# A change to a kernel

A Trainium2 kernel in raw Bass. Each change is traced through the code before it is run; then its result is given, and at the end why.

## The inputs

From the reference program:

~~~python
kernel_name = 'mk_flamingo_gated_d2_seqx_r8_1c8099'
~~~

The reference program's inputs, by name, type and shape:

~~~text
x: float32 [8, 128, 128]
ctx_1024: float32 [8, 128, 128]
mask_BxS2_bf0: bool [8, 128]
g_xattn: float32 [2]
g_ffn: float32 [2]
L0_xattn_Wq: float32 [128, 1024]
L0_xattn_Wk: float32 [128, 1024]
L0_xattn_Wv: float32 [128, 1024]
L0_xattn_Wo: float32 [1024, 128]
L0_xattn_bo: float32 [128]
L0_ffn_gate_w: float32 [12, 128]
L0_ffn_expert_bias: float32 [12]
L0_ffn_w1: float32 [8, 256, 128]
L0_ffn_w2: float32 [8, 128, 256]
L1_xattn_Wq: float32 [128, 128]
L1_xattn_bq: float32 [128]
L1_xattn_Wk: float32 [128, 128]
L1_xattn_bk: float32 [128]
L1_xattn_Wv: float32 [128, 128]
L1_xattn_bv: float32 [128]
L1_xattn_Wo: float32 [128, 128]
L1_xattn_bo: float32 [128]
L1_ffn_router_w: float32 [128, 8]
L1_ffn_router_b: float32 [8]
L1_ffn_routed_w1: float32 [8, 128, 64]
L1_ffn_routed_w3: float32 [8, 128, 64]
L1_ffn_routed_w2: float32 [8, 64, 128]
L1_ffn_shared_w1: float32 [2, 128, 64]
L1_ffn_shared_w3: float32 [2, 128, 64]
L1_ffn_shared_w2: float32 [2, 64, 128]
~~~

## The kernel

This version passes the check below. Parts that the changes do not touch are left out, as marked.

~~~python
import math
from contextlib import ExitStack
import numpy as np
import concourse.bass as bass
from concourse import mybir
F32 = mybir.dt.float32
F32R = mybir.dt.float32r
BF16 = mybir.dt.bfloat16
U8 = mybir.dt.uint8
ALU = mybir.AluOpType
ACT = mybir.ActivationFunctionType
X = mybir.AxisListType.X
P = 128
B = 8
T = B * P
HALF = T // 2
# ... lines 17 to 35 left out
def ring_order():
    uses = [("k", 0, 0), ("k", 0, 1), ("t", 0, 0), ("v", 0, 0), ("q", 0, 0), ("q", 0, 1), ("v", 0, 1)]
    for u in range(UNITS):
        s = u // 2 + 1
        if s < STEPS:
            uses += ([("k", s, 0), ("q", s, 0), ("k", s, 1)] if u % 2 == 0 else
                     [("q", s, 1), ("v", s, 0), ("v", s, 1)])
        uses += {4: [("t", 0, 1)], 12: [("t", 1, 0)], 13: [("l", 0, 0)], 14: [("k1", 0), ("k1", 1)],
                 15: [("v1", 0), ("v1", 1)]}.get(u, [])
# ... lines 45 to 56 stand in the diff
        if pair1(n) < C1 - 1:
            uses.append(("b", n))
        uses += {2: [("l", 1, 1)], 4: [("g", 1)]}.get(n, [])
# ... lines 60 to 68 stand in the diff
def build(nc, x, ctxT, mask, g_x, g_f, w0, wo0, bo0, gw0, gb0, f0w1, f0w2,
          wqk1, bqk1, wv1, bv1, wo1, bo1, gw1, gb1, f1w13, f1w2,
          ident, causal, k_rows, zeros, pairs, rev0, rev1, out):
    with ExitStack() as ctx:
        def sb(name, shape, dt=F32):
            return ctx.enter_context(nc.sbuf_tensor(name, shape, dt))
        def sem(name):
            return ctx.enter_context(nc.semaphore(name))
        x_sb = sb("x_sb", [P, B, P])
# ... lines 78 to 96 left out
        xn = sb("xn", [P, B, P])
        xnT = sb("xnT", [P, HALF])
        xnT_hi = sb("xnT_hi", [P, T], F32R)
        xnT_lo = sb("xnT_lo", [P, T], F32R)
# ... lines 101 to 110 left out
        q1s = arena_r[:, 0:4 * T].rearrange("p (i t) -> p i t", i=4)
# ... lines 112 to 134 left out
        q1_hi = sb("q1_hi", [P, HALF], F32R)
        q1_lo = sb("q1_lo", [P, HALF], F32R)
# ... lines 137 to 145 left out
        gate0 = sb("gate0", [P, B, E0])
        gate1 = sb("gate1", [P, HB, 2, 32])
        wzero = sb("wzero", [P, B])
        gateT = q1_hi
# ... lines 150 to 156 left out
        f1_r = sb("f1_r", [P, 2, 2 * C1 * P], F32R)
        f1_hi, f1_lo = f1_r[:, 0], f1_r[:, 1]
        k1_hi, k1_lo = f1_r[:, 0, 0:T], f1_r[:, 1, 0:T]
# ... lines 160 to 168 stand in the diff
            return slice(HB * h, HB * (h + 1))
        def batch(b):
            return slice(P * b, P * (b + 1))
# ... lines 172 to 175 left out
        def area(*name):
            return MB if name in SPARE else SLOT[AREA[name] % 3]
        in_x = [sem("in_x0"), sem("in_x1")]
        in_ctx = [sem("in_ctx0"), sem("in_ctx1")]
        in_id, in_mask, in_misc, in_r0, in_f0, in_f0w2, in_wo, in_w1, in_wv1, in_r1, in_f1, in_f1w2 = (
            sem(n) for n in ("in_id", "in_mask", "in_misc", "in_r0", "in_f0", "in_f0w2", "in_wo", "in_w1", "in_wv1",
                             "in_r1", "in_f1", "in_f1w2"))
        in_rows = sem("in_rows")
        in_w0 = [sem("in_w0a"), sem("in_w0b")]
        consts, ctx_hi, ctx_lo, mask_done, tanh_done, bog_done, bqk_done = (
            sem(n) for n in ("consts", "ctx_hi", "ctx_lo", "mask_done", "tanh_done", "bog_done", "bqk_done"))
        w_first = sem("w_first")
        w_hi, w_lo, f0_his, f0_los, f1_his, f1_los, w1_his, w1_los = (
            sem(n) for n in ("w_hi", "w_lo", "f0_his", "f0_los", "f1_his", "f1_los", "w1_his", "w1_los"))
        full = [sem("full0"), sem("full1")]
        logit_in = sem("logit_in")
        q_ready, k_ready, v_ready = sem("q_ready"), sem("k_ready"), sem("v_ready")
        scores, masked, maxed, shifted, turned, expd, o_full, o_sum, o_done = (
            sem(n) for n in ("scores", "masked", "maxed", "shifted", "turned", "expd", "o_full", "o_sum", "o_done"))
        stat, rstds, normed_, hi_, lo_, flat_, biased, res = (
            sem(n) for n in ("stat", "rstd", "xn", "xhi", "xlo", "xflat", "biased", "res"))
        diff, ediff, gated = ([sem(f"{n}{i}") for i in range(2)] for n in ("diff", "ediff", "gated"))
        h_full, hid_done, y_full, added = (sem(n) for n in ("h_full", "hid_done", "y_full", "added"))
        k1_his, k1_los, v1_done, v1_clear, v1_pad, k_moved = (
# ... lines 200 to 208 stand in the diff
        gate_clear = sem("gate_clear")
        gate_hi, gate_lo, pairs_done, in_pairs = sem("gate_hi"), sem("gate_lo"), sem("pairs_done"), sem("in_pairs")
        h1_full, silu1, up1, y1_full = (sem(n) for n in ("h1_full", "silu1", "up1", "y1_full"))
        fin, stored = sem("fin"), sem("stored")
        order = {e: [sem(f"{e}_order"), 0] for e in ("dve", "pool")}
        def link(eng, name, ins):
# ... lines 215 to 217 left out
            eng.wait_ge(c[0], c[1])
        def ring(name):
            return MB[:, USE[name] % 2, :]
        def wait_full(eng, name):
            eng.wait_ge(full[USE[name] % 2], USE[name] // 2 + 1)
        def ring_read(kind, a, b=0):
            return {"k": (k_ready, 2 * a + b + 1), "q": (q_ready, 2 * a + b + 1), "v": (v_ready, 2 * a + b + 1),
                    "t": (lo_, nth(a, b)), "l": (logit_in, nth(a, b)),
# ... lines 226 to 232 stand in the diff
        def wait_area(eng, *name):
            if name in SPARE:
                for r in range(2):
                    wait_full(eng, ("a", SPARE.index(name), r))
            else:
# ... lines 238 to 246 stand in the diff
            def spread(dst, src, n, s):
                sp.dma_start(dst, src.rearrange("(a t) -> a t", a=1).to_broadcast([P, n])).then_inc(s, 16)
            xt = x.rearrange("b t d -> t b d")
            sp.dma_start(x_sb[:, seqs(0), :], xt[:, seqs(0), :]).then_inc(in_x[0], 16)
            sp.dma_start(w0_raw[:, 0], w0[0]).then_inc(in_w0[0], 16)
            sp.dma_start(id_sb[:], ident).then_inc(in_id, 16)
            sp.dma_start(causal_sb[:], causal).then_inc(in_mask, 16)
            spread(mask_u8[:], mask, T, in_mask)
            sp.dma_start(x_sb[:, seqs(1), :], xt[:, seqs(1), :]).then_inc(in_x[1], 16)
            sp.dma_start(ctx_f[:, half(1)], ctxT[:, half(1)]).then_inc(in_ctx[1], 16)
            sp.dma_start(w0_raw[:, 1], w0[1]).then_inc(in_w0[1], 16)
            sp.dma_start(k_rows_sb[:], k_rows).then_inc(in_rows, 16)
# ... lines 259 to 262 left out
            for g in range(2, G):
                sp.wait_ge(*((w_first, 2) if g == 2 else (w_lo, 2)))
                sp.dma_start(w0_raw[:, g % 2], w0[g]).then_inc(in_w0[g % 2], 16)
            sp.dma_start(wo_sb[:], wo0.rearrange("c p n -> p c n")).then_inc(in_wo, 16)
            sp.dma_start(gw_sb[0][:], gw0).then_inc(in_r0, 16)
            spread(gb_sb[0][:], gb0, E0, in_r0)
            spread(rev_sb[0][:], rev0, E0, in_r0)
            sp.dma_start(ew_raw[:].rearrange("p (e n) -> p e n", e=E0F), f0w1.rearrange("e p n -> p e n")
                         ).then_inc(in_f0, 16)
            sp.dma_start(f0_w2[:].rearrange("p e c n -> p e (c n)"), f0w2.rearrange("e p n -> p e n")
                         ).then_inc(in_f0w2, 16)
            sp.dma_start(w1_raw[:], wqk1).then_inc(in_w1, 16)
            sp.dma_start(bqk_raw[:], bqk1).then_inc(in_w1, 16)
            sp.dma_start(wv1_sb[:], wv1).then_inc(in_wv1, 16)
            spread(bv1_sb[:], bv1, P, in_wv1)
            sp.dma_start(wo1_sb[:], wo1).then_inc(in_wv1, 16)
            sp.dma_start(gw_sb[1][:], gw1).then_inc(in_r1, 16)
            spread(gb_sb[1][:], gb1, E1, in_r1)
            spread(rev_sb[1][:], rev1, E1, in_r1)
            def send_heads(dram, c, src, sent):
                sp.dma_start(dram.rearrange("i (j r) t -> (i j) r t", j=4)[:, DH1 * c:DH1 * (c + 1), :], src.bitcast(F32)
                             ).then_inc(sent, 16)
            def place_heads(dst, dram, moved):
# ... lines 286 to 293 stand in the diff
            sp.wait_ge(k1_los, 2)
            for c, src in enumerate((k1_hi, k1_lo, k1_hi)):
                send_heads(k_dram, c, src, k_sent)
            sp.wait_ge(k_sent, 48)
            place_heads(k1s, k_dram, k_moved)
            sp.wait_ge(f0_los, 4)
            sp.dma_start(ew_raw[:, 0:2 * P * C1].rearrange("p (e n) -> p e n", e=C1), f1w13.rearrange("e p n -> p e n")
                         ).then_inc(in_f1, 16)
# ... lines 302 to 316 stand in the diff
                sp.dma_start(ot[:, 2 * k:2 * k + 2, :], xn[:, 2 * k:2 * k + 2, :]).then_inc(stored, 16)
            sp.wait_ge(stored, 64)
        @block.gpsimd
        def _(pool):
# ... lines 321 to 330 left out
            def split_w0(gr, part):
                sl = slice(0, 512) if part == 0 else slice(512, 768)
# ... lines 333 to 354 left out
            def normalise1(b):
                pool.wait_ge(o_sum1, 3 * (b + 1))
                g.tensor_tensor(oT1[:, batch(b)], o_sb[:, b % 2, 0:P], R1[:, b % 2], ALU.mult).then_inc(o_done1, 1)
# ... lines 358 to 363 left out
            g.memset(k1_lo.bitcast(F32), 0.0).then_inc(row_made, 1)
# ... lines 365 to 373 left out
            hooks = {0: [lambda: split_w0(2, 0), lambda: split_w0(2, 1)],
# ... lines 375 to 388 left out
            hooks = {0: [lambda: add_bias(2, 1)], 4: [lambda: split_f1(0), lambda: split_f1(1)],
# ... lines 390 to 400 left out
        def _(act):
            sc = nc.scalar
            def split_ctx(h):
                act.wait_ge(in_ctx[h], 16)
                sc.activation(ctxT_hi[:, half(h)], ctx_f[:, half(h)], ACT.Copy).then_inc(ctx_hi, 1)
            def split_w0(gr, part):
                sl = slice(0, 512) if part == 0 else slice(512, 768)
                act.wait_ge(in_w0[gr % 2], 16 * (gr // 2 + 1))
                sc.activation(w0_hi[:, gr, sl], w0_raw[:, gr % 2, sl], ACT.Copy).then_inc(w_hi, 1)
            def split_f0(piece):
                sl = slice(512 * piece, 512 * (piece + 1))
                act.wait_ge(in_f0, 16)
                sc.activation(f0_hi[:, sl], ew_raw[:, sl], ACT.Copy).then_inc(f0_his, 1)
            def split_f1(piece):
                sl = slice(320 * piece, 320 * (piece + 1))
                act.wait_ge(in_f1, 16)
                if piece == 0:
                    act.wait_ge(k_sent, 48)
                sc.activation(f1_hi[:, sl], ew_raw[:, sl], ACT.Copy).then_inc(f1_his, 1)
# ... lines 420 to 424 left out
            def xnT_hi_copy(n, h):
                name = ("t", n, h)
                wait_full(act, name)
                sc.activation(xnT_hi[:, half(h)], ring(name), ACT.Copy).then_inc(hi_, 1)
# ... lines 429 to 435 left out
            def keys0(s, p):
# ... lines 437 to 440 left out
                ins = sc.activation(kT[:, s % 2, p, :], ring(name), ACT.Copy)
                ins.then_inc(k_ready, 1)
            def values0(s, w):
# ... lines 444 to 447 left out
                ins = sc.activation(v0[:, s % 2, 2 * w:2 * w + 2, :], ring(name).rearrange("p (b n) -> p b n", b=2),
                                    ACT.Copy)
                ins.then_inc(v_ready, 1)
            def exp0(u, b):
                act.wait_ge(turned, 2 * u + b + 1)
                if u:
                    act.wait_ge(o_full, u)
                sc.activation(PT[:, b], TP[:, b, :].rearrange("p (h q) -> p h q", h=H4), ACT.Exp).then_inc(expd, 1)
            def keys1(h):
# ... lines 457 to 463 stand in the diff
                act.wait_ge(row_made, 1)
                sc.activation(k1_hi, k1_lo.bitcast(F32), ACT.Identity, bias=k_rows_sb[:, 0:1]).then_inc(row_made, 1)
            def queries1(h):
# ... lines 467 to 473 stand in the diff
                act.wait_ge(v1_clear, 16)
                heads = slice(HB * h, HB * (h + 1)), slice(None), slice(DH1 * i, DH1 * (i + 1))
                sc.activation(v1pad[:, :, i].rearrange("p b (j d) -> p b j d", j=4)[:, *heads],
                              v1f[:].rearrange("p b (j d) -> p b j d", j=4)[:, *heads], ACT.Copy).then_inc(v1_pad, 1)
            def silu0(n, c):
                act.wait_ge(h_full, 2 * n + c + 1)
                if n > 1:
# ... lines 481 to 490 stand in the diff
                    wait_full(act, ("o", b - 3))
                elif b == j == 0:
                    act.wait_ge(full[USE["y0", 1, 1] % 2], USE["y0", 1, 1] // 2 + 1)
                ins = sc.activation(PT1[b % 3][:, 2 * j:2 * j + 2], area("t", b, j)[:].rearrange("p j (i q) -> p j i q", i=4),
                                    ACT.Exp)
                ins.then_inc(expd1, 1)
            def copy_outputs(b):
                name = ("o", b)
                wait_full(act, name)
                if b > 1:
                    act.wait_ge(o_done1, b - 1)
                sc.activation(o_sb[:, b % 2], ring(name)[:, 0:2 * P], ACT.Copy).then_inc(o_copied, 1)
            def silu_1(n):
# ... lines 504 to 510 stand in the diff
                wait_full(act, name)
# ... lines 512 to 518 stand in the diff
                sc.activation(sel, sel_raw, ACT.Copy).then_inc(pairs_done, 1)
            act.dma_start(ctx_f[:, half(0)], ctxT[:, half(0)]).then_inc(in_ctx[0], 16)
            split_w0(0, 0)
# ... lines 522 to 525 left out
            xnT_hi_copy(0, 0)
# ... lines 527 to 534 left out
            sc.activation(tanh_g[:], gates_in[:], ACT.Tanh).then_inc(tanh_done, 1)
            hooks = {0: [lambda: split_w0(2, 0), lambda: split_w0(2, 1)], 2: [lambda: split_w0(3, 0), lambda: split_w0(3, 1)],
# ... lines 537 to 539 left out
                     12: [lambda: xnT_hi_copy(1, 0)], 14: [lambda: keys1(0), lambda: keys1(1)]}
            for u in range(UNITS):
# ... lines 542 to 552 left out
                        values0(s, 1)
                for hook in hooks.get(u, ()):
                    hook()
# ... lines 556 to 564 stand in the diff
                for hook in hooks.get(n, ()):
                    hook()
# ... lines 567 to 584 stand in the diff
            copy_outputs(B - 3)
            sc.activation(spare[:], tanh_g[:, 0:1], ACT.Silu)
            copy_outputs(B - 2)
            xnT_hi_copy(3, 0)
            copy_outputs(B - 1)
            hooks = {1: [lambda: gates_hi(0)], 2: [lambda: xnT_hi_copy(3, 1)], 5: [lambda: gates_hi(1)]}
            for n in range(N1):
                silu_1(n)
                for hook in hooks.get(n, ()):
                    hook()
        @block.vector
        def _(dve):
# ... lines 597 to 612 left out
            def xnT_lo_copy(n, h):
                name = ("t", n, h)
                dve.wait_ge(hi_, nth(n, h))
                if n % 2:
                    v.tensor_copy(xnT[:], ring(name)).then_inc(flat_, 1)
                ins = v.tensor_tensor(xnT_lo[:, half(h)], ring(name), xnT_hi[:, half(h)].bitcast(F32), ALU.subtract)
                ins.then_inc(lo_, 1)
# ... lines 620 to 652 left out
            def normalise(u):
# ... lines 654 to 657 left out
                v.transpose(sumT[:], OC[:, 1, 0:P].rearrange("p (c r) -> p c r", r=32)).then_inc(o_sum, 1)
# ... lines 659 to 750 left out
            def split_w1(j):
                sl = slice(P * j, P * (j + 1))
# ... lines 753 to 755 left out
            def keys1(h):
                name = ("k1", h)
                dve.wait_ge(k1_his, h + 1)
                ins = v.scalar_tensor_tensor(k1_lo[:, half(h)], ring(name), bqk[:, 1:2], k1_hi[:, half(h)].bitcast(F32),
                                             ALU.add, ALU.subtract)
                ins.then_inc(k1_los, 1)
            def queries1(h):
                name = ("q1", h)
                dve.wait_ge(q1_his, h + 1)
# ... lines 765 to 770 stand in the diff
                dve.wait_ge(in_wv1, 48)
                ins = v.tensor_tensor(v1f[:, seqs(h), :], by_seq(ring(name)),
                                      bv1_sb[:].unsqueeze(1).to_broadcast([P, HB, P]), ALU.add)
                ins.then_inc(v1_done, 1)
            def max1(b, j):
                wait_area(dve, "s", b, j)
                ins = v.tensor_reduce(NM[:].rearrange("p (j r) -> p j r", r=32)[:, 2 * j:2 * j + 2, 24:28],
                                      area("s", b, j)[:].rearrange("p j (i k) -> p j i k", i=4), X, ALU.max, negate=True)
                ins.then_inc(maxed1, 1)
            def shift1(b):
                name = ("m", b)
                wait_full(dve, name)
                wait_queries(dve, b)
                v.tensor_tensor(q1s[:, :, batch(b)], q1s[:, :, batch(b)].bitcast(F32),
                                ring(name)[:, 0:P].unsqueeze(1).to_broadcast([P, 4, P]), ALU.add).then_inc(shifted1, 1)
            def normalise1(b):
                dve.wait_ge(o_copied, b + 1)
                v.transpose(sumT[:], o_sb[:, b % 2, P:2 * P].rearrange("p (c r) -> p c r", r=32)).then_inc(o_sum1, 1)
                dve.wait_ge(o_sum1, 3 * b + 1)
                v.reciprocal(rsum1[:], sumT[:, :, 0:4]).then_inc(o_sum1, 1)
                dve.wait_ge(o_sum1, 3 * b + 2)
                if b > 1:
                    dve.wait_ge(o_done1, b - 1)
                v.transpose(R1[:, b % 2].rearrange("p (c i d) -> p c i d", c=4, i=4),
                            rsum1[:].unsqueeze(3).to_broadcast([P, 4, 4, DH1])).then_inc(o_sum1, 1)
                if b == B - 1:
                    dve.wait_ge(o_sum1, 3 * (b + 1))
                    dve.wait_ge(o_done1, b)
                    v.tensor_tensor(oT1[:, batch(b)], o_sb[:, b % 2, 0:P], R1[:, b % 2], ALU.mult).then_inc(o_done1, 1)
            def hidden1(n):
                h, c = n // C1, pair1(n)
# ... lines 802 to 808 stand in the diff
                else:
                    ins.then_inc(up1, 1)
                    wait_full(dve, ("b", n))
                    dve.wait_ge(up1, 2 * n + 1)
                    v.tensor_tensor(hid[:, n % 2, 1, :], hid[:, n % 2, 1, :], ring(("b", n)), ALU.mult).then_inc(up1, 1)
            def gates_lo(h):
                dve.wait_ge(gate_hi, h + 1)
                v.tensor_tensor(gateT[32:64, :], ring(("g", h))[32:64, :], gateT[32:64, :].bitcast(F32), ALU.subtract
                                ).then_inc(gate_lo, 1)
# ... lines 818 to 824 stand in the diff
            split_ctx(0)
            normed(0, 0)
            split_w0(1)
            xnT_lo_copy(0, 0)
            make_mask(0)
            hooks = {1: [lambda: split_ctx(1)], 2: [lambda: statistics(0, 1), output_bias], 3: [lambda: normed(0, 1)],
                     4: [lambda: xnT_lo_copy(0, 1)], 5: [lambda: make_mask(1)],
                     10: [lambda: stats_after(1, 0), bias_qk],
                     11: [lambda: split_w1(0), lambda: split_w1(1), lambda: normed(1, 0)],
                     12: [lambda: xnT_lo_copy(1, 0)], 13: [lambda: route_best(0, 0, (0,))],
                     14: [lambda: route_best(0, 0, (1,)), lambda: keys1(0), lambda: keys1(1)],
                     15: [lambda: values1(0), lambda: values1(1), lambda: route_gates(0, 0)]}
            for u in range(UNITS):
# ... lines 838 to 845 left out
                for hook in hooks.get(u, ()):
                    hook()
            normalise(UNITS - 1)
            hooks = {0: [lambda: residual(0, 1, 0)], 1: [lambda: residual(0, 1, 1), lambda: stats_after(1, 1)],
# ... lines 850 to 875 stand in the diff
                    max1(b + 1, 1)
                for hook in mid.get(b, ()):
                    hook()
                normalise1(b - 2)
                for hook in late.get(b, ()):
                    hook()
            normalise1(B - 2)
            xnT_lo_copy(3, 0)
            normalise1(B - 1)
# ... lines 885 to 887 left out
            hooks = {0: [lambda: route_gates(1, 0), lambda: stats_after(3, 1), lambda: gates_lo(0), lambda: normed(3, 1)], 1: [lambda: xnT_lo_copy(3, 1)],
                     2: [lambda: route_best(1, 1)], 3: [lambda: route_gates(1, 1)], 4: [lambda: gates_lo(1)],
                     5: [lambda: finish(0, 0), lambda: finish(0, 1)]}
            for n in range(N1):
                hidden1(n)
                for hook in hooks.get(n, ()):
# ... lines 894 to 897 left out
        def _(pe):
            mm = nc.tensor.matmul
            taken = [0]
            def take(name):
# ... lines 902 to 908 stand in the diff
                ins.then_inc(full[USE[name] % 2], 1)
            def three(out_, w, m, start=True, stop=True):
                mm(out_, w[0], m[0], start=True, stop=False)
                mm(out_, w[0], m[1], start=False, stop=False)
                return mm(out_, w[1], m[0], start=False, stop=True)
            def keep_clock(dst, times):
# ... lines 915 to 923 stand in the diff
                pe.wait_ge(normed_, HB * nth(n, h))
                if n == h == 0:
                    pe.wait_ge(in_id, 16)
                for b in range(HB):
                    ins = nc.tensor.transpose(bank[:, batch(b)], xn[:, HB * h + b, :], id_sb[:])
                done(name, ins)
# ... lines 930 to 934 left out
            def keys0(s, p):
                h, g = s // G, s % G
                name = ("k", s, p)
                bank = take(name)
# ... lines 939 to 1010 left out
            def logits(n, h):
                name = ("l", n, h)
                bank = take(name)
                ne = E0 if n == 0 else E1
                pe.wait_ge(flat_, nth(n, h))
                pe.wait_ge((in_r0, in_r1)[n], 48)
                for b in range(HB):
                    ins = mm(bank[:, ne * b:ne * (b + 1)], xnT[:, batch(b)], gw_sb[n][:], start=True, stop=True)
                done(name, ins)
# ... lines 1020 to 1048 left out
            def keys1(h):
                name = ("k1", h)
                bank = take(name)
                pe.wait_ge(w1_los, 2)
                done(name, three(bank, (w1_hi[:, P:2 * P], w1_lo[:, P:2 * P]), (ctxT_hi[:, half(h)], ctxT_lo[:, half(h)])))
            def values1(h):
                name = ("v1", h)
                bank = take(name)
                pe.wait_ge(in_wv1, 48)
                for b in range(HB):
                    ins = mm(bank[:, batch(b)], ctx_f[:, batch(HB * h + b)], wv1_sb[:], start=True, stop=True)
                done(name, ins)
            def queries1(h):
                name = ("q1", h)
# ... lines 1063 to 1073 stand in the diff
            def area_for(*name):
                if name in SPARE:
                    for r in range(2):
                        take(("a", SPARE.index(name), r))
                elif AREA[name] > 2:
                    pe.wait_ge(*area_read(*AREAS[AREA[name] - 3]))
                elif AREA[name] == 2:
                    pe.wait_ge(added, N0)
                else:
                    pe.wait_ge(hid_done, 2 * (N0 - 1 + AREA[name]))
                return area(*name)
            def area_done(name, last):
                if name in SPARE:
                    for r in range(2):
                        last[r].then_inc(full[r], 1)
                else:
                    last[1].then_inc(slot_full[AREA[name] % 3], 1)
            def scores1(b, j):
                name = ("s", b, j)
                bank = area_for(*name)
                pe.wait_ge(k_moved, 16)
                wait_queries(pe, b)
                last = [None, None]
                for i in range(4):
                    for r in range(2):
                        rows = slice(32 * (2 * j + r), 32 * (2 * j + r + 1))
                        last[r] = mm(bank[:, r, batch(i)], q1s[rows, i, batch(b)], k1s[rows, i, batch(b)],
                                     start=True, stop=True)
                area_done(name, last)
# ... lines 1103 to 1110 stand in the diff
                    for r in range(2):
                        rows = slice(32 * (2 * j + r), 32 * (2 * j + r + 1))
                        last[r] = mm(bank[:, r, batch(i)], k1s[rows, i, batch(b)], q1s[rows, i, batch(b)],
                                     start=True, stop=True)
                area_done(name, last)
            def maxima1(b):
                name = ("m", b)
                bank = take(name)
                pe.wait_ge(maxed1, 2 * (b + 1))
                done(name, nc.tensor.transpose(bank[:, 0:P], NM[:], id_sb[:]))
            def values_of(b):
                bank = take(("o", b))
                pe.wait_ge(expd1, 2 * (b + 1))
                pe.wait_ge(v1_pad, 4 * (b // HB + 1))
                for i in range(4):
                    for j in range(4):
                        rows = slice(32 * j, 32 * (j + 1))
                        mm(bank[rows, 0:P], v1pad[:, b, i, rows], PT1[b % 3][:, j, i, :], start=(i == 0), stop=(i == 3))
            def sums_of(b):
                name = ("o", b)
                for i in range(4):
                    for j in range(4):
                        rows = slice(32 * j, 32 * (j + 1))
                        ins = mm(ring(name)[rows, P:2 * P], row_of[:, i, :], PT1[b % 3][:, j, i, :],
                                 start=(i == 0), stop=(i == 3))
                done(name, ins)
            def outputs1(b):
                values_of(b)
                sums_of(b)
            def output1(h, w):
# ... lines 1141 to 1143 left out
                for b in range(2):
                    ins = mm(bank[:, batch(b)], oT1[:, batch(HB * h + 2 * w + b)], wo1_sb[:], start=True, stop=True)
                done(name, ins)
            def hidden1(n):
                h, c = n // C1, pair1(n)
                if n == 0:
                    pe.wait_ge(f1_los, 4)
                    pe.wait_ge(lo_, nth(3, 0))
                    pe.wait_ge(*area_read("t", B - 2, 1))
                elif n == 1:
                    pe.wait_ge(*area_read("t", B - 1, 0))
                elif n > 1:
                    pe.wait_ge(up1, 2 * (n - 1))
                    if n == C1:
# ... lines 1158 to 1164 stand in the diff
                first, last = n % C1 == 0, n % C1 == C1 - 1
                pe.wait_ge(up1, 2 * (n + 1))
                if n == 0:
# ... lines 1168 to 1174 stand in the diff
                name = ("g", h)
                bank = take(name)
                if h == 0:
                    keep_clock(bank[:, 256:512], 10)
                pe.wait_ge(gated[1], h + 1)
                for b in range(HB):
                    ins = nc.tensor.transpose(bank[0:64, batch(b)], gate1[:, b].rearrange("p g e -> p (g e)"), id_sb[:])
                done(name, ins)
            def spread_gates(n):
                name = ("b", n)
                bank = take(name)
# ... lines 1186 to 1188 left out
                done(name, mm(bank, pair_sel[:, c, :], gateT[:], start=True, stop=True))
# ... lines 1190 to 1198 left out
            hooks = {4: [lambda: xn_transposes(0, 1)], 12: [lambda: xn_transposes(1, 0)], 13: [lambda: logits(0, 0)],
                     14: [lambda: keys1(0), lambda: keys1(1)], 15: [lambda: values1(0), lambda: values1(1)]}
            pe.wait_ge(consts, 8)
            for u in range(UNITS + 1):
# ... lines 1203 to 1219 left out
                for hook in hooks.get(u, ()):
# ... lines 1221 to 1224 left out
                    turn0(u, 1)
                if u in (8, 9):
                    output0(0, u - 8)
# ... lines 1228 to 1236 stand in the diff
                if n + 1 < N0:
                    hidden0(n + 1)
# ... lines 1239 to 1266 stand in the diff
                    output1(0, 1)
                    turned1(b, 0)
# ... lines 1269 to 1279 stand in the diff
                turned1(b, 0)
                turned1(b, 1)
            outputs1(B - 2)
            xn_transposes(3, 0)
            outputs1(B - 1)
            logits(1, 0)
# ... lines 1286 to 1293 left out
            xn_transposes(3, 1)
# ... lines 1295 to 1351 left out
~~~

## The check

Each version is built for the chip and then run in the instruction-level simulator with its race detector on. The run must end, and the outputs must be finite and agree with the reference within bounds. A version can fail by a data race, a semaphore race, a deadlock, NaN or inf, wrong values, a read of memory that it has not written, or a refusal by the build. The simulator fills memory that was never written with NaN and refuses most reads of bytes that still belong to an earlier tile.

## Change 1, to the kernel above

~~~diff
--- before.py
+++ after.py
@@ -45,12 +45,13 @@
         uses += {8: [("y0", 0, 0)], 9: [("y0", 0, 1)]}.get(u, [])
     for n in range(N0):
         uses += {0: [("y0", 1, 0)], 1: [("y0", 1, 1)], 4: [("t", 1, 1)], 5: [("l", 0, 1)], 10: [("t", 2, 0), ("q1", 0)],
-                 13: [("a", 0, 0), ("a", 0, 1)], 14: [("a", 1, 0), ("a", 1, 1)], 15: [("m", 0)]}.get(n, [])
-    uses += [("a", 2, 0), ("a", 2, 1), ("w", 0), ("t", 2, 1), ("m", 1), ("q1", 1), ("o", 0), ("m", 2)]
-    uses += [("p", i) for i in range(4)]
-    for b in range(3, B):
-        uses += ([("m", 7), ("y1", 0, 0), ("y1", 0, 1), ("o", 5)] if b == 7 else
-                 [("m", 3), ("o", 1)] if b == 3 else [("o", b - 2), ("m", b)])
+                 11: [("p", 0, 0), ("p", 0, 1)], 12: [("p", 0, 2), ("p", 0, 3), ("a", 0, 0), ("a", 0, 1)],
+                 13: [("a", 1, 0), ("a", 1, 1), ("m", 0)],
+                 14: [("a", 2, 0), ("a", 2, 1), ("a", 3, 0), ("a", 3, 1)], 15: [("m", 1)]}.get(n, [])
+    uses += [("o", 0), ("o", 1), ("t", 2, 1), ("m", 2), ("q1", 1)]
+    uses += [("p", 1, i) for i in range(4)] + [("m", 3)]
+    for b in range(4, B):
+        uses += [("m", 7), ("y1", 0, 0), ("y1", 0, 1), ("o", 5)] if b == 7 else [("o", b - 2), ("m", b)]
     uses += [("o", B - 2), ("t", 3, 0), ("o", B - 1), ("l", 1, 0)]
     uses += [("y1", 1, 0), ("y1", 1, 1), ("g", 0), ("b", 1), ("t", 3, 1)]
     for n in range(2, N1):
@@ -60,9 +61,9 @@
     return uses
 RING = ring_order()
 USE = {name: k for k, name in enumerate(RING)}
-SPARE = [("s", 0, 0), ("s", 0, 1), ("t", 0, 0)]
-AREAS = [("s", 1, 0), ("s", 1, 1), ("t", 0, 1)]
-for seq in range(1, B):
+SPARE = [("s", 0, 0), ("s", 0, 1), ("s", 1, 0), ("s", 1, 1)]
+AREAS = [("t", 0, 0), ("t", 0, 1), ("s", 2, 0), ("t", 1, 0), ("t", 1, 1), ("s", 2, 1)]
+for seq in range(2, B):
     AREAS += [("s", seq + 1, 0), ("s", seq + 1, 1)] if seq + 1 < B else []
     AREAS += [("t", seq, 0), ("t", seq, 1)]
 AREA = {name: k for k, name in enumerate(AREAS)}
@@ -160,9 +161,9 @@
         f1_w2 = sb("f1_w2", [P, C1, P])
         hid = sb("hid", [P, 2, 2, HALF])
         k_dram = nc.dram_tensor("k_dram", (4, P, T), F32, kind="Internal").ap()
-        q_dram = nc.dram_tensor("q_dram", (4, P, HALF), F32, kind="Internal").ap()
         SP, TP, OC, MB = (ctx.enter_context(nc.psum_tensor(n, [P, 2, 512], F32)) for n in ("SP", "TP", "OC", "MB"))
         SLOT = [SP, TP, OC]
+        HID1, SUM1 = [SLOT[AREA["t", b, j] % 3] for b, j in ((B - 2, 1), (B - 1, 0))], SLOT[AREA["t", B - 1, 1] % 3]
         def half(h):
             return slice(HALF * h, HALF * (h + 1))
         def seqs(h):
@@ -200,9 +201,8 @@
             sem(n) for n in ("k1_his", "k1_los", "v1_done", "v1_clear", "v1_pad", "k_moved"))
         warm_set = sem("warm_set")
         row_made, row_sent = sem("row_made"), sem("row_sent")
-        k_sent, q_sent = sem("k_sent"), sem("q_sent")
-        q1_his, q1_los, placed = sem("q1_his"), sem("q1_los"), sem("placed")
-        q_moved = [sem(f"q_moved{i}") for i in range(2)]
+        k_sent = sem("k_sent")
+        q1_his, q1_los, placed, placed_too = sem("q1_his"), sem("q1_los"), sem("placed"), sem("placed_too")
         slot_full = [sem(f"slot_full{i}") for i in range(3)]
         maxed1, shifted1, expd1, o_copied, o_sum1, o_done1 = (
             sem(n) for n in ("maxed1", "shifted1", "expd1", "o_copied", "o_sum1", "o_done1"))
@@ -226,7 +226,7 @@
                     "y0": (res, 2 * a + b + 1), "y1": (res, 4 + 2 * a + b + 1),
                     "k1": (k1_los, a + 1), "v1": (v1_done, a + 1), "q1": (q1_los, a + 1),
                     "m": (shifted1, a + 1), "o": (o_copied, a + 1), "g": (gate_lo, a + 1),
-                    "p": (placed, a + 1), "a": ((maxed1, 1), (maxed1, 2), (expd1, 1))[a if kind == "a" else 0],
+                    "p": (placed, b + 3) if a else ((placed, placed_too)[b % 2], b // 2 + 1), "a": (maxed1, a + 1),
                     "b": (up1, 2 * a + 2)}[kind]
         def area_read(kind, b, j):
             return (maxed1 if kind == "s" else expd1), 2 * b + j + 1
@@ -238,9 +238,10 @@
                 eng.wait_ge(slot_full[AREA[name] % 3], AREA[name] // 3 + 1)
         def wait_queries(eng, b):
             if b < HB:
-                eng.wait_ge(q_moved[b // 2], 16)
+                eng.wait_ge(placed, 2)
+                eng.wait_ge(placed_too, 2)
             else:
-                eng.wait_ge(placed, 4)
+                eng.wait_ge(placed, 6)
         block = ctx.enter_context(nc.Block())
         @block.sync
         def _(sp):
@@ -286,8 +287,7 @@
                 sp.dma_start(dst.bitcast(F32), dram.rearrange("i p t -> p i t")).then_inc(moved, 16)
             sp.wait_ge(row_made, 2)
             send_heads(k_dram, 3, k1_hi, row_sent)
-            send_heads(q_dram, 3, k1_lo[:, 0:HALF], row_sent)
-            sp.wait_ge(row_sent, 32)
+            sp.wait_ge(row_sent, 16)
             wait_full(sp, ("v", STEPS - 1, 1))
             sp.wait_ge(scores, UNITS)
             spread(v1pad.rearrange("p b i n -> p (b i n)"), zeros, 4 * T, v1_clear)
@@ -302,15 +302,6 @@
             sp.wait_ge(v1_done, 2)
             sp.dma_start(sel_raw, pairs).then_inc(in_pairs, 16)
             sp.dma_start(f1_w2[:], f1w2.rearrange("e p n -> p e n")).then_inc(in_f1w2, 16)
-            sp.wait_ge(q1_his, 1)
-            send_heads(q_dram, 0, q1_hi[:], q_sent)
-            send_heads(q_dram, 1, q1_hi[:], q_sent)
-            sp.wait_ge(q1_los, 1)
-            send_heads(q_dram, 2, q1_lo[:], q_sent)
-            sp.wait_ge(q_sent, 48)
-            for w in range(2):
-                tok = slice(2 * P * w, 2 * P * (w + 1))
-                place_heads(q1s[:, :, tok], q_dram[:, :, tok], q_moved[w])
             ot = out.rearrange("b t d -> t b d")
             for k in range(4):
                 sp.wait_ge(fin, k + 1)
@@ -457,7 +448,7 @@
                 name = ("k1", h)
                 wait_full(act, name)
                 act.wait_ge(bqk_done, 1)
-                act.wait_ge(row_sent, 32)
+                act.wait_ge(row_sent, 16)
                 sc.activation(k1_hi[:, half(h)], ring(name), ACT.Identity, bias=bqk[:, 1:2]).then_inc(k1_his, 1)
             def key_rows():
                 act.wait_ge(in_rows, 16)
@@ -467,7 +458,7 @@
                 name = ("q1", h)
                 wait_full(act, name)
                 if h:
-                    act.wait_ge(q_sent, 48)
+                    wait_full(act, ("p", 0, 3))
                 sc.activation(q1_hi[:], ring(name), ACT.Identity, bias=bqk[:, 0:1]).then_inc(q1_his, 1)
             def values1(h, i):
                 act.wait_ge(v1_done, h + 1)
@@ -481,10 +472,10 @@
                     act.wait_ge(y_full, n - 1)
                 bank = (SP, TP)[n % 2]
                 sc.activation(hid[:, n % 2, c, :], bank[:, c, :], ACT.Silu).then_inc(hid_done, 1)
-            def place_queries(i):
-                name = ("p", i)
+            def place_queries(h, i):
+                name = ("p", h, i)
                 wait_full(act, name)
-                sc.activation(q1s[:, i, half(1)], ring(name), ACT.Copy).then_inc(placed, 1)
+                sc.activation(q1s[:, i, half(h)], ring(name), ACT.Copy).then_inc(placed, 1)
             def exp1(b, j):
                 wait_area(act, "t", b, j)
                 if b > 2:
@@ -504,7 +495,7 @@
                 act.wait_ge(h1_full, n + 1)
                 if n > 1:
                     act.wait_ge(up1, 2 * (n - 1))
-                bank = (OC, SP)[n % 2]
+                bank = HID1[n % 2]
                 sc.activation(hid[:, n % 2, 0, :], bank[:, 0, :], ACT.Silu).then_inc(silu1, 1)
             def gates_hi(h):
                 name = ("g", h)
@@ -512,7 +503,7 @@
                 if h:
                     act.wait_ge(up1, 2 * C1)
                 else:
-                    act.wait_ge(placed, 4)
+                    act.wait_ge(placed, 6)
                 sc.activation(gateT[0:64, :], ring(name)[0:64, :], ACT.Copy).then_inc(gate_hi, 1)
             def select_rows():
                 act.wait_ge(in_pairs, 16)
@@ -556,9 +547,10 @@
                 if s >= STEPS:
                     exp0(u, 0)
                 exp0(u, 1)
-            hooks = {4: [lambda: xnT_hi_copy(1, 1)],
+            hooks = {4: [lambda: xnT_hi_copy(1, 1)], 5: [select_rows],
                      6: [lambda: values1(0, 0), lambda: values1(0, 1)], 7: [lambda: values1(0, 2), lambda: values1(0, 3)],
-                     8: [lambda: values1(1, 0), lambda: values1(1, 1)], 9: [lambda: values1(1, 2), lambda: values1(1, 3)], 10: [lambda: xnT_hi_copy(2, 0)], 11: [lambda: queries1(0)], 12: [select_rows]}
+                     8: [lambda: values1(1, 0), lambda: values1(1, 1)], 9: [lambda: values1(1, 2), lambda: values1(1, 3)], 10: [lambda: xnT_hi_copy(2, 0)], 11: [lambda: queries1(0)],
+                     12: [lambda: place_queries(0, 0), lambda: place_queries(0, 2)]}
             for n in range(N0):
                 silu0(n, 0)
                 silu0(n, 1)
@@ -567,18 +559,21 @@
             sc.activation(spare[:], tanh_g[:, 0:1], ACT.Exp)
             exp1(0, 0)
             exp1(0, 1)
-            xnT_hi_copy(2, 1)
-            queries1(1)
-            copy_outputs(0)
             exp1(1, 0)
             exp1(1, 1)
+            copy_outputs(0)
+            xnT_hi_copy(2, 1)
+            copy_outputs(1)
+            queries1(1)
+            exp1(2, 0)
             for i in range(4):
-                place_queries(i)
+                place_queries(1, i)
+            exp1(2, 1)
             hooks = {4: [lambda: split_f1(0), lambda: split_f1(1)], 5: [lambda: split_f1(2), lambda: split_f1(3)]}
-            for b in range(2, B):
+            for b in range(3, B):
                 for hook in hooks.get(b, ()):
                     hook()
-                if 2 < b < B - 1:
+                if 3 < b < B - 1:
                     copy_outputs(b - 2)
                 exp1(b, 0)
                 exp1(b, 1)
@@ -765,6 +760,10 @@
                 ins = v.scalar_tensor_tensor(q1_lo[:], ring(name), bqk[:, 0:1], q1_hi[:].bitcast(F32),
                                              ALU.add, ALU.subtract)
                 ins.then_inc(q1_los, 1)
+            def place_queries(i):
+                name = ("p", 0, i)
+                wait_full(dve, name)
+                v.tensor_copy(q1s[:, i, half(0)], ring(name)).then_inc(placed_too, 1)
             def values1(h):
                 name = ("v1", h)
                 wait_full(dve, name)
@@ -802,7 +801,7 @@
                 dve.wait_ge(silu1, n + 1)
                 if n > 1:
                     dve.wait_ge(y1_full, n - 1)
-                bank = (OC, SP)[n % 2]
+                bank = HID1[n % 2]
                 ins = v.tensor_tensor(hid[:, n % 2, 1, :], hid[:, n % 2, 0, :], bank[:, 1, :], ALU.mult)
                 if c == C1 - 1:
                     ins.then_inc(up1, 2)
@@ -818,7 +817,7 @@
             def finish(h, w):
                 b = HB * h + 2 * w
                 dve.wait_ge(y1_full, C1 * (h + 1))
-                v.scalar_tensor_tensor(xn[:, b:b + 2, :], TP[:, h, 2 * P * w:2 * P * (w + 1)].rearrange("p (b d) -> p b d", b=2),
+                v.scalar_tensor_tensor(xn[:, b:b + 2, :], SUM1[:, h, 2 * P * w:2 * P * (w + 1)].rearrange("p (b d) -> p b d", b=2),
                                        tanh_g[:, 3:4], x_sb[:, b:b + 2, :], ALU.mult, ALU.add).then_inc(fin, 1)
             statistics(0, 0)
             split_w0(0)
@@ -850,26 +849,28 @@
                      2: [lambda: normed(1, 1)], 3: [lambda: xnT_lo_copy(1, 1)],
                      4: [lambda: route_best(0, 1, (0,))], 5: [lambda: route_best(0, 1, (1,))],
                      6: [lambda: route_gates(0, 1)], 7: [lambda: stats_of_sum(0)], 8: [lambda: normed(2, 0)],
-                     9: [lambda: xnT_lo_copy(2, 0), lambda: queries1(0)], 12: [lambda: max1(0, 0)],
-                     13: [lambda: max1(0, 1)], 14: [lambda: shift1(0)]}
+                     9: [lambda: xnT_lo_copy(2, 0), lambda: queries1(0)], 10: [lambda: place_queries(1)],
+                     11: [lambda: place_queries(3), lambda: max1(0, 0), lambda: max1(0, 1)],
+                     12: [lambda: shift1(0), lambda: max1(1, 0)], 13: [lambda: max1(1, 1)], 14: [lambda: shift1(1)]}
             dve.wait_ge(consts, 6)
             for n in range(N0):
                 expert0(n)
                 for hook in hooks.get(n, ()):
                     hook()
             stats_of_sum(1)
-            max1(1, 0)
+            max1(2, 0)
             normed(2, 1)
-            max1(1, 1)
+            max1(2, 1)
             xnT_lo_copy(2, 1)
-            shift1(1)
-            max1(2, 0)
+            shift1(2)
+            max1(3, 0)
             queries1(1)
-            max1(2, 1)
+            max1(3, 1)
+            normalise1(0)
             mid = {7: [lambda: residual(1, 0, 0), lambda: residual(1, 0, 1),
                                                        lambda: stats_after(3, 0)]}
             late = {7: [lambda: normed(3, 0)]}
-            for b in range(2, B):
+            for b in range(3, B):
                 shift1(b)
                 if b + 1 < B:
                     max1(b + 1, 0)
@@ -902,7 +903,7 @@
                 k = USE[name]
                 assert taken[0] == k, (name, k, taken[0])
                 taken[0] += 1
-                if k > 1 and RING[k - 2][0] != "w":
+                if k > 1:
                     pe.wait_ge(*ring_read(*RING[k - 2]))
                 return MB[:, k % 2, :]
             def done(name, ins):
@@ -915,9 +916,6 @@
                 for _ in range(times):
                     ins = mm(dst, warm_sb[:, 0:P], warm_sb[:, 0:dst.shape[-1]], start=True, stop=True)
                 return ins
-            def fill_wait(b):
-                name = ("w", b)
-                done(name, keep_clock(take(name)[:, 0:256], 16))
             def xn_transposes(n, h):
                 name = ("t", n, h)
                 bank = take(name)
@@ -1063,11 +1061,11 @@
                 bank = take(name)
                 pe.wait_ge(lo_, nth(2, h))
                 done(name, three(bank, (w1_hi[:, 0:P], w1_lo[:, 0:P]), (xnT_hi[:, half(h)], xnT_lo[:, half(h)])))
-            def spread_queries(i):
-                name = ("p", i)
+            def spread_queries(h, i):
+                name = ("p", h, i)
                 bank = take(name)
                 pe.wait_ge(pairs_done, 1)
-                pe.wait_ge(q1_los, 2)
+                pe.wait_ge(q1_los, h + 1)
                 rows = slice(32 * i, 32 * (i + 1))
                 mm(bank, head_sel[rows, 0], q1_hi[rows, :], start=True, stop=False)
                 done(name, mm(bank, head_sel[rows, 1], q1_lo[rows, :], start=False, stop=True))
@@ -1103,8 +1101,6 @@
             def turned1(b, j):
                 name = ("t", b, j)
                 bank = area_for(*name)
-                if b == j == 0:
-                    keep_clock(bank[:, 0, 0:256], 8)
                 pe.wait_ge(shifted1, b + 1)
                 last = [None, None]
                 for i in range(4):
@@ -1158,7 +1154,7 @@
                         pe.wait_ge(lo_, nth(3, 1))
                 for k in range(2):
                     o = slice(2 * P * c + P * k, 2 * P * c + P * (k + 1))
-                    ins = three((OC, SP)[n % 2][:, k, :], (f1_hi[:, o], f1_lo[:, o]), (xnT_hi[:, half(h)], xnT_lo[:, half(h)]))
+                    ins = three(HID1[n % 2][:, k, :], (f1_hi[:, o], f1_lo[:, o]), (xnT_hi[:, half(h)], xnT_lo[:, half(h)]))
                 ins.then_inc(h1_full, 1)
             def expert1(n):
                 h, c = n // C1, pair1(n)
@@ -1168,7 +1164,7 @@
                     pe.wait_ge(in_f1w2, 16)
                     pe.wait_ge(*area_read("t", B - 1, 1))
                 for t in range(HB):
-                    ins = mm(TP[:, h, batch(t)], hid[:, n % 2, 1, batch(t)], f1_w2[:, c, :],
+                    ins = mm(SUM1[:, h, batch(t)], hid[:, n % 2, 1, batch(t)], f1_w2[:, c, :],
                              start=(first and t == 0), stop=last, skip_group_check=True)
                 ins.then_inc(y1_full, 1)
             def gates_turn(h):
@@ -1228,9 +1224,12 @@
                 if u == UNITS - 1:
                     hidden0(0)
             hooks = {0: [lambda: output0(1, 0)], 1: [lambda: output0(1, 1)], 4: [lambda: xn_transposes(1, 1)],
-                     5: [lambda: logits(0, 1)], 10: [lambda: xn_transposes(2, 0)], 14: [lambda: scores1(0, 1)],
-                     15: [lambda: maxima1(0), lambda: scores1(1, 0)]}
-            mid = {10: [lambda: queries1(0)], 13: [lambda: scores1(0, 0)]}
+                     5: [lambda: logits(0, 1)], 10: [lambda: xn_transposes(2, 0)],
+                     12: [lambda: spread_queries(0, 2), lambda: spread_queries(0, 3)], 13: [lambda: scores1(0, 1)],
+                     14: [lambda: scores1(1, 0)],
+                     15: [lambda: turned1(0, 0), lambda: turned1(0, 1), lambda: maxima1(1)]}
+            mid = {10: [lambda: queries1(0)], 11: [lambda: spread_queries(0, 0), lambda: spread_queries(0, 1)],
+                   12: [lambda: scores1(0, 0)], 13: [lambda: maxima1(0)], 14: [lambda: scores1(1, 1)]}
             for n in range(N0):
                 for hook in hooks.get(n, ()):
                     hook()
@@ -1239,28 +1238,29 @@
                 for hook in mid.get(n, ()):
                     hook()
                 expert0(n)
-            scores1(1, 1)
-            turned1(0, 0)
-            turned1(0, 1)
-            fill_wait(0)
-            xn_transposes(2, 1)
-            maxima1(1)
-            scores1(2, 0)
-            scores1(2, 1)
-            queries1(1)
-            outputs1(0)
             turned1(1, 0)
             turned1(1, 1)
-            maxima1(2)
+            values_of(0)
+            scores1(2, 0)
+            sums_of(0)
+            values_of(1)
+            scores1(2, 1)
+            xn_transposes(2, 1)
             scores1(3, 0)
             scores1(3, 1)
-            spread_queries(0)
-            spread_queries(1)
+            maxima1(2)
+            sums_of(1)
+            queries1(1)
             turned1(2, 0)
-            spread_queries(2)
             turned1(2, 1)
-            spread_queries(3)
-            for b in range(3, B):
+            for i in range(4):
+                spread_queries(1, i)
+            maxima1(3)
+            scores1(4, 0)
+            scores1(4, 1)
+            turned1(3, 0)
+            turned1(3, 1)
+            for b in range(4, B):
                 if b == B - 1:
                     maxima1(b)
                     output1(0, 0)
@@ -1269,11 +1269,8 @@
                     turned1(b, 1)
                     outputs1(b - 2)
                     break
-                if b == 3:
-                    maxima1(b)
                 values_of(b - 2)
-                if b > 3:
-                    maxima1(b)
+                maxima1(b)
                 scores1(b + 1, 0)
                 scores1(b + 1, 1)
                 sums_of(b - 2)
~~~

### Trace

1. The hunks, in diff order.
- `ring_order`: drops `("w", 0)`, adds `("p", 0, i)` and `("a", 3, r)`, and lists `("o", 0), ("o", 1), ("t", 2, 1), ("m", 2), ("q1", 1)` after the N0 loop.
- `SPARE`/`AREAS`: four spare score areas in MB; SP, TP and OC are assigned in a new order.
- `q_dram` is removed; `HID1` and `SUM1` choose banks by `AREA`.
- Semaphores: `q_sent` and `q_moved` go, `placed_too` comes; `ring_read` entries for "p" and "a" change, as do the `wait_queries` counts.
- SP: the `q_dram` traffic is removed; `row_sent` falls from 32 to 16.
- ACT: `place_queries(h, i)`, `HID1`, `placed` 6, `select_rows` moved to 5, new order of `exp1` and `copy_outputs`.
- DVE: its own `place_queries`, `HID1`/`SUM1`, max and shift moved earlier, `normalise1(0)` before the loop.
- PE: `take` loses its "w" test, `fill_wait` is removed, `spread_queries(h, i)` is new, hooks and the straight-line sequence are reordered, and `values_of`/`sums_of` are split around other work.

2. Does PE take ring entries in list order, as `assert taken[0] == k` demands? At n=10 it takes t(2,0), then q1(0). At n=11 mid takes p00, p01. At n=12 the hooks take p02, p03 and mid takes a00, a01. At n=13 they take a10, a11, then m0; at n=14, a2 and a3; at n=15, m1, since the two `turned1` are not spare. Afterwards come o0, o1, t21, m2, q1(1), p10..p13, m3, then for b=4 o2, m4, up to m7, y1, y1, o5. This equals the list, so the assertion holds.

3. Parity of the spare areas. If UNITS is 16 and STEPS is 8 (line left out), a00 has index 68, m0 72, a20 73, a21 74, a30 75, a31 76, m1 77. The a2 pair therefore starts on an odd slot, while `last[r].then_inc(full[r], 1)` counts by r. Both slots are taken before the area is written, with waits on a11 and m0, and each of `full[0]` and `full[1]` rises by one. Readers wait for both entries, so the counts agree.

4. "a" release: `(maxed1, a + 1)`. SPARE 0..3 are s00, s01, s10, s11, and DVE runs their `max1` in that order, so the counts are 1..4. This closes.

5. "p" release for h=0: even i uses `placed` and odd i uses `placed_too`, count i//2+1. ACT places 0 and 2 and DVE 1 and 3. `wait_queries` wants 2 and 2. For h=1, `placed` reaches b+3, ending at 6. These agree. `queries1(1)` on ACT waits for `("p", 0, 3)` full; PE completes matmuls in program order, so every earlier read of `q1_hi` by `spread_queries(0, ...)` is over. `q1_lo` is rewritten only after that ACT write.

6. Banks: t(6,1) has AREA 25, so TP; t(7,0) 26, so OC; t(7,1) 27, so SP. HID1 and SUM1 are distinct, and the existing waits name exactly t(B-2,1), t(B-1,0) and t(B-1,1).

7. Removed SP block: `q_sent` and `q_moved` have no remaining printed waiter, and both `row_sent` waits became 16 with one `send_heads` left. `q1s` lies in `arena_r`, whose other tenants are left out; whether the new n=12 writes overlap a live tenant cannot be read here.

8. N0 hooks: can DVE and PE block each other? DVE hook 11 needs scores1(0,1), issued by PE at n=13, and PE gets there past expert0(12), whose exact wait is left out. DVE hook 12 needs m0 (PE mid 13), and hook 13 needs scores1(1,1) (PE mid 14). The lead is at most two steps; no cycle shows in printed lines.

9. The straight-line PE part, with the ring's two slots. Consecutive indices are o0=k, o1=k+1, t21=k+2, m2=k+3 (78 to 81 under step 3's count). PE issues `turned1(1, 0)`, `turned1(1, 1)`, `values_of(0)`, `scores1(2, 0)`, `sums_of(0)`, `values_of(1)`, `scores1(2, 1)`, `xn_transposes(2, 1)`, `scores1(3, 0)`, `scores1(3, 1)`, `maxima1(2)`, `sums_of(1)`.
- `take(("t", 2, 1))` waits for o0's release, `o_copied >= 1`. `sums_of(0)` came earlier with `done(name, ins)`, and ACT's `copy_outputs(0)` precedes its `xnT_hi_copy(2, 1)`. This is met.
- `take(("m", 2))` waits on `RING[k - 2]`, which for m2 is o1. `ring_read` gives `(o_copied, a + 1)`, so `o_copied >= 2`.

10. Who raises `o_copied` to 2? Only `copy_outputs` increments it, and ACT's second call is `copy_outputs(1)`. It begins with `wait_full(act, ("o", 1))`, that is `full[USE % 2] >= USE // 2 + 1`. The increment for o1 is the `done(name, ins)` at the end of `sums_of(1)`; `values_of` ends without `done`. In PE's queue `sums_of(1)` stands after `maxima1(2)`.

11. Could something else push that `full` semaphore high enough? Each ring entry adds one on its parity, spare pairs included (step 3). Before `sums_of(1)`, all predecessors of o1 on that parity have signalled, giving USE // 2, one short. The next entry on that slot is m2 itself, behind the same wait. t21 signals the other parity. So nothing else fills the gap.

12. Could PE pass the wait? `pe.wait_ge` holds PE's instruction stream, and the Trainium skill grants TensorE only a pull-ahead of weight loads while matmuls stay in program order, so `sums_of(1)` does not run ahead. The cycle is PE waiting for `o_copied` 2, ACT waiting for o1 full, and o1 full behind PE's wait. DVE also stops, at `shift1(2)`, which waits for m2 full.

13. Remaining places: `maxima1(3)` follows p13 and waits p12, met by ACT in order. For b=4 to 6, `values_of(b - 2)` is also followed by `maxima1(b)` before `sums_of(b - 2)`, but m(b) directly follows o(b-2) on the other slot, so there is no cycle there. Only the o1/m2 pair, two apart, closes one.

14. Weighing: the cycle of steps 9 to 12 does not depend on timing and rests on printed lines. The arena overlap of step 7 is only an unknown. Forecast: the kernel builds, runs into the straight-line part, and should hang with PE at the take for `("m", 2)`.

Verdict before the run: it deadlocks (chance of passing: 3 in 100).

### Result

The version deadlocked.

~~~text
DeadlockException: Deadlock detected!
simulate(): machine quiescent with 18 timeline(s) still parked — deadlock:
  core 0 I-101: parked on SemWait { wait: SyncWait { sync_type: semaphore, id: 200, ant_name: Some("fin"), wait_mode: sem_ge_imm, wait_value: Some(1), wait_reg: None }, receive_overhead_ns: 0 }
  core 0 I-1567: parked on SemWait { wait: SyncWait { sync_type: semaphore, id: 136, ant_name: Some("full1"), wait_mode: sem_ge_imm, wait_value: Some(41), wait_reg: None }, receive_overhead_ns: 11 }
  core 0 I-249: parked on SemWait { wait: SyncWait { sync_type: semaphore, id: 189, ant_name: Some("o_sum1"), wait_mode: sem_ge_imm, wait_value: Some(3), wait_reg: None }, receive_overhead_ns: 35 }
[cut]
~~~

## Trying a fix

Steps 9 to 12 of the trace found this cycle. The printed `full1 >= 41` is the index 81 of `("m", 2)`, so `shift1(2)` waits for it; PE's own line falls in the cut part. With this ring order, a repair must put `sums_of(1)` ahead of `take(("m", 2))`.

~~~diff
--- before.py
+++ after.py
@@ -1249,6 +1249,6 @@
             scores1(3, 0)
             scores1(3, 1)
+            sums_of(1)
             maxima1(2)
-            sums_of(1)
             queries1(1)
             turned1(2, 0)
~~~

With `sums_of(1)` first, `("o", 1)` becomes full, `copy_outputs(1)` raises `o_copied` to 2 and the take for `("m", 2)` passes. Ring order and counts stay the same, since `sums_of` takes no entry. Recounting the later takes, areas and `placed` waits shows no second cycle. The remaining risk is a fault behind this one, such as a bank of the tail in left-out lines that still follows the old assignment, or wrong values. Chance of passing: 87 in 100.

The patched version passed the check.

The run confirms that issuing `sums_of(1)` before `maxima1(2)` ends the cycle, with ring order and banks unchanged; the patched version was not run on a chip. The patch cures the fault. It gives up placing the second sums behind the turn of the maxima: nothing now stands between `sums_of(1)` and the take that waits for its copy. The index 81 in the cause rests on step 3's guess at `UNITS` and `STEPS`. No other printed place needs mending.

## Why change 1 failed

The deciding rule comes from the code: a ring slot is reused only after the entry two places earlier has been read, so that entry must be signalled by work ahead of the `take` in PE's own queue. In the starting kernel, `outputs1(0)` issued its values and sums together, before the `take` of any later entry. A chip would hang too (not run): the Trainium skill's page "Debugging Trainium Hangs" lists unsatisfiable semaphore waits as a cause of hangs.

The trace in hindsight. The forecast before the run was right, and steps 9 to 12 decided it. The message bears out step 3's count, whose lines for `UNITS` and `STEPS` are left out. Step 7 left the arena overlap open and step 8 an unprinted `expert0` wait; both rested on left-out lines. The stalled run reached DVE code after the N0 loop, which bears out step 8's finding of no cycle there. The patched version passed with those parts unchanged, and with the later pairs of step 13 as they were, so no second fault lay behind the first in this check.

To carry over. When a ring's order changes and a producer is split so that its signal comes later, check each `take` between the two halves: the entry two places earlier must already be signalled by instructions ahead of it in the same queue.
